# A change to a kernel

A Trainium2 kernel in raw Bass for eight cores. Each change is traced through the code before it is run; then its result is given, and at the end why.

## The inputs

From the reference program:

~~~python
kernel_name = 'mk_sandwich_d1_jaxref_2048_ee11a4'
def setup_inputs(seed: int = 0):
    np.random.seed(seed)
    _w = jnp.asarray
    def _L0_attn_setup():
        import jax, jax.numpy as jnp
        import numpy as np
        B, T, C = (4, 4096, 2048)
        def _scan_op(a, bb):
            g_i, v_i = a
            g_j, v_j = bb
            return (g_j * g_i, g_j * v_i + v_j)
        key = jax.random.key(seed)
        k1, k2 = jax.random.split(key)
        x = jax.random.normal(k1, (B, T, C), dtype=jnp.float32)
        W = jax.random.normal(k2, (2 * C, C), dtype=jnp.float32) * (1.0 / np.sqrt(C))
        b = jnp.zeros((2 * C,), dtype=jnp.float32)
        return {'x': x, 'W': W, 'b': b}
    _L0_attn_in = _L0_attn_setup()
    def _L0_ffn_setup():
        import jax, jax.numpy as jnp
        import numpy as np
        B, S, D, H = (8, 4096, 2048, 5120)
        def ternarize_weight(w):
            abs_mean = jnp.maximum(jnp.mean(jnp.abs(w)), 1e-05)
            thr = 0.7 * abs_mean
            one = jnp.ones((), dtype=w.dtype)
            q = jnp.where(w > thr, one, jnp.where(w < -thr, -one, jnp.zeros((), dtype=w.dtype)))
            return w + jax.lax.stop_gradient(q * abs_mean - w)
        key = jax.random.key(seed)
        k1, k2, k3 = jax.random.split(key, 3)
        x = jax.random.normal(k1, (B, S, D), dtype=jnp.float32)
        w_fc = jax.random.normal(k2, (H, D), dtype=jnp.float32) / np.sqrt(D).astype(np.float32)
        w_proj = jax.random.normal(k3, (D, H), dtype=jnp.float32) / np.sqrt(H).astype(np.float32)
        return {'x': x, 'w_fc': w_fc, 'w_proj': w_proj}
    _L0_ffn_in = _L0_ffn_setup()
    _d = {
        "L0_attn_x": _L0_attn_in["x"],
        "L0_attn_W": _L0_attn_in["W"],
        "L0_attn_b": _L0_attn_in["b"],
        "L0_ffn_w_fc": _L0_ffn_in["w_fc"],
        "L0_ffn_w_proj": _L0_ffn_in["w_proj"],
    }
    _x0 = _d["L0_attn_x"]
    _d["L0_attn_x"] = jax.random.normal(jax.random.fold_in(jax.random.key(seed), 1), (16, 2048, 2048), dtype=_x0.dtype)
    del _x0
    return _d
~~~

## The kernel

This version passes the check below. Parts that the changes do not touch are left out, as marked.

~~~python
import contextlib
import numpy as np
import concourse.bass as bass
import concourse.mybir as mybir
from concourse.bass_utils import run_bass_kernel_spmd
F32 = mybir.dt.float32
BF16 = mybir.dt.bfloat16
FP8 = mybir.dt.float8e4
AF = mybir.ActivationFunctionType
ALU = mybir.AluOpType
AX = mybir.AxisListType
T, C, D, H = 4096, 2048, 4096, 5120
SEQ = 2048
EPS = 1e-5
P = 128
KC = C // P
NP = C // P
CHA = 256
NA = T // CHA
TA = CHA // P
CHF = 512
NF = T // CHF
TF = CHF // P
HT = H // P
NCB = C // 512
HG = 2
NW = 5
NST = 4
NPC = 5
HH = HT // 2
NS = 14
NZ = 7
QDT = FP8
class Line:
    def __init__(self, sem):
        self.sem, self.n, self.todo, self.seen = sem, 0, [], {}
    def wait(self, *marks):
        for m in marks:
            if m is None:
                continue
            if isinstance(m, list):
                self.wait(*m)
                continue
            sem, v = m
            if self.seen.get(sem.name, 0) >= v:
                continue
            self.seen[sem.name] = v
            self.todo.append(lambda e, sem=sem, v=v: e.wait_ge(sem, v))
    def do(self, f, *marks):
        self.wait(*marks)
        self.n += 1
        sem = self.sem
        self.todo.append(lambda e: f(e).then_inc(sem, 1))
        return (sem, self.n)
    def quiet(self, f, *marks):
        self.wait(*marks)
        self.todo.append(f)
    def dma(self, slot, f, *marks):
        self.wait(*marks)
        slot.n += 16
        sem, n = slot.sem, slot.n
        self.todo.append(lambda e: f(e).then_inc(sem, 16))
        return (sem, n)
    def play(self, e):
        for f in self.todo:
            f(e)
class Slot:
    def __init__(self, sem):
        self.sem, self.n = sem, 0
class op:
    @staticmethod
    def activation(*a, **k):
        return lambda e: e.activation(*a, **k)
    @staticmethod
    def bn_aggr(*a, **k):
        return lambda e: e.bn_aggr(*a, **k)
    @staticmethod
    def bn_stats(*a, **k):
        return lambda e: e.bn_stats(*a, **k)
    @staticmethod
    def copy(*a, **k):
        return lambda e: e.copy(*a, **k)
    @staticmethod
    def dma_start(*a, **k):
        return lambda e: e.dma_start(*a, **k)
    @staticmethod
    def matmul(*a, **k):
        return lambda e: e.matmul(*a, **k)
    @staticmethod
    def memset(*a, **k):
        return lambda e: e.memset(*a, **k)
    @staticmethod
    def scalar_tensor_tensor(*a, **k):
        return lambda e: e.scalar_tensor_tensor(*a, **k)
    @staticmethod
    def tensor_copy(*a, **k):
        return lambda e: e.tensor_copy(*a, **k)
    @staticmethod
    def tensor_reduce(*a, **k):
        return lambda e: e.tensor_reduce(*a, **k)
    @staticmethod
    def tensor_scalar(*a, **k):
        return lambda e: e.tensor_scalar(*a, **k)
    @staticmethod
    def tensor_tensor(*a, **k):
        return lambda e: e.tensor_tensor(*a, **k)
    @staticmethod
    def tensor_tensor_scan(*a, **k):
        return lambda e: e.tensor_tensor_scan(*a, **k)
    @staticmethod
    def transpose(*a, **k):
        return lambda e: e.transpose(*a, **k)
def build_program():
    nc = bass.Bass("TRN2", target_bir_lowering=False)
    x_d = nc.dram_tensor("x", [T // P, P, C], F32, kind="ExternalInput").ap()
    w_d = nc.dram_tensor("W", [NP, 2, 2, P, 8 * P], F32, kind="ExternalInput").ap()
    bT_d = nc.dram_tensor("bT", [P, D // P], F32, kind="ExternalInput").ap()
    wfc_d = nc.dram_tensor("wfc", [HT, 2, P, 8 * P], F32, kind="ExternalInput").ap()
    wpj_d = nc.dram_tensor("wpj", [2, HH, 2, P, 2 * 512], F32, kind="ExternalInput").ap()
    id32_d = nc.dram_tensor("id32", [P, P], F32, kind="ExternalInput").ap()
    out_d = nc.dram_tensor("out", [T // P, P, C], F32, kind="ExternalOutput").ap()
    x1_d = nc.dram_tensor("x1_s", [T // P, P, C], F32).ap()
    qfc_d = nc.dram_tensor("qfc_s", [HT, P, KC * P], QDT).ap()
    xh_d = nc.dram_tensor("xh_s", [T // P, P, C], BF16).ap()
    w7_d = nc.dram_tensor("w7_s", [7, P, 2, HH, 512], QDT).ap()
    h_d = nc.dram_tensor("h_s", [T // P, P, HT * P], BF16).ap()
    est = contextlib.ExitStack()
    sem = lambda n: est.enter_context(nc.semaphore(n))
    slots = lambda n, k: [Slot(sem(f"{n}{i}")) for i in range(k)]
    with est:
        PE, DVE, ACT, POOL, SP = (Line(sem("s_" + n)) for n in ("pe", "dve", "act", "pool", "sp"))
        def sb(stack, n, s, d):
            return stack.enter_context(nc.sbuf_tensor(n, s, d))
        bT = sb(est, "bT_sb", [P, D // P], F32)
        id32 = sb(est, "id32_sb", [P, P], F32)
        mhalf = sb(est, "mhalf", [P, 1], F32)
        def columns(name, names, w):
            t = sb(est, name, [P, w * len(names)], F32)
            return {n: t[:, w * i:w * i + w] for i, n in enumerate(names)}
        amc = columns("amc", ("am_fc", "thr_fc", "nthr_fc", "am_pj", "thr_pj", "nthr_pj", "amsq_pj", "red"), 1)
        acc = sb(est, "acc", [P, 80], F32)
        st1 = sb(est, "st1", [P, 24], F32)
        st2 = sb(est, "st2", [P, 24], F32)
        st4 = [st1, st2]
        sm = columns("sm", ("mv1", "mv2", "mv3", "mv4"), 2)
        s1 = columns("s1", ("ve1", "rs1", "nm1", "ve2", "rs2", "ve3", "rs3", "nm3", "ve4", "rs4", "sc4", "bs4"), 1)
        nm2 = sb(est, "nm2", [P, T // P], F32)
        cm = contextlib.ExitStack()
        xin = sb(cm, "xin", [P, C], F32)
        xn = sb(cm, "xn", [P, C], BF16)
        slab = [sb(cm, f"slab{i}", [P, 1024], F32) for i in range(3)]
        xr = sb(cm, "xr", [P, C], F32)
        qst = [sb(cm, f"qst{i}", [P, 1024], QDT) for i in range(3)]
        xn3 = sb(cm, "xn3", [P, C], BF16)
        cm.close()
        cp = contextlib.ExitStack()
        xb = [sb(cp, f"xb{i}", [P, C // 2], F32) for i in range(2)]
        y = [sb(cp, f"y{i}", [P, C], F32) for i in range(2)]
        hs1 = sb(cp, "hs1", [P, HH, P], BF16)
        pc_b = [sb(cp, f"pc{i}", [P, HH, P], BF16) for i in range(3, NPC)]
        cp.close()
        cw = contextlib.ExitStack()
        sb(cw, "gap0", [P, 12 * 1024], FP8)
        xr2 = sb(cw, "xr2", [P, C], F32)
        sb(cw, "gap1", [P, 12 * 1024], FP8)
        NX = 4
        hTx = sb(cw, "hTx", [P, NX, CHA], F32)
        cw.close()
        cf = contextlib.ExitStack()
        wx1 = sb(cf, "wx1", [P, 4, 3, 1024], QDT)
        sb(cf, "gap2", [P, 12 * 1024], FP8)
        hst_b = [sb(cf, f"hst_b{i}", [P, TF, HG, P], BF16) for i in range(NST)]
        wx2 = sb(cf, "wx2", [P, 1, 3, 1024], QDT)
        cf.close()
        sb(est, "below", [P, 39 * 1024], FP8)
        psA = [est.enter_context(nc.psum_tensor(f"psA{i}", [P, 512], F32)) for i in range(4)]
        psB = est.enter_context(nc.psum_tensor("psB", [P, 2048], F32))
        bankA = [t[:, :] for t in psA]
        bankB = [psB[:, i * 512:(i + 1) * 512] for i in range(4)]
        ra = contextlib.ExitStack()
        wt = sb(ra, "wt", [P, NP, 2, KC * P], BF16)
        xnT = [sb(ra, f"xnT{i}", [P, KC, CHA], BF16) for i in range(2)]
        gt = [sb(ra, f"gt{i}", [P, CHA], F32) for i in range(2)]
        NHT = 21
        hTr = sb(ra, "hTr", [P, NHT, CHA], F32)
        ra.close()
        rf = contextlib.ExitStack()
        xn1T0 = sb(rf, "xn1T0", [P, KC, CHF], BF16)
        zb = [sb(rf, f"zb{i}", [P, CHF], F32) for i in range(NZ)]
        wq = sb(rf, "wq", [P, HT, KC * P], QDT)
        xn1T1 = sb(rf, "xn1T1", [P, KC, CHF], BF16)
        q4 = [sb(rf, f"q4_{i}", [P, 4, 512], QDT) for i in range(2)]
        q5 = [sb(rf, f"q5_{i}", [P, 5, 512], QDT) for i in range(2)]
        tx = sb(rf, "tx", [P, KC // 2, CHF // 2], BF16)
        wx0 = sb(rf, "wx0", [P, 9, 3, 1024], QDT)
        rf.close()
        xn1T = [xn1T0, xn1T1]
        wx = [t[:, g] for t, n in ((wx0, 9), (wx1, 4), (wx2, 1)) for g in range(n)]
        rh = contextlib.ExitStack()
        sb(rh, "gap3", [P, 126 * 1024], FP8)
        hst_a = [sb(rh, f"hst_a{i}", [P, TF, HG, P], BF16) for i in range(NST)]
        rh.close()
        rp = contextlib.ExitStack()
        pc = [sb(rp, f"pc{i}", [P, HH, P], BF16) for i in range(3)] + pc_b
        hs0 = sb(rp, "hs0", [P, HH, P], BF16)
        w7 = {}
        w7_half = lambda m, c: w7.__setitem__((m, c), sb(rp, f"w7_{m}{c}", [P, HH, 512], QDT))
        w7_half(6, 1)
        for m in (3, 4, 1, 2):
            w7_half(m, 0)
            w7_half(m, 1)
        w7_half(6, 0)
        sb(rp, "gap4", [P, 6 * 1024], FP8)
        for m in (5, 7):
            w7_half(m, 0)
            w7_half(m, 1)
        rp.close()
        hsum = [hs0, hs1]
        d_c = slots("d_c", 1)[0]
        d_xh = slots("d_xh", 1)[0]
        d_w = slots("d_slab", NW)
        d_xin = slots("d_xin", 1)[0]
        d_tr = slots("d_tr", 2)
        d_xr = slots("d_xr", 2)
        d_xb = slots("d_xb", 2)
        d_st = slots("d_st", 2)
        d_q7 = slots("d_q7", 2)
        d_q = slots("d_q", 3)
        d_wq = slots("d_wq", 10)
        d_wp = slots("d_wp", 7)
        d_hs = slots("d_hs", NST)
        d_pc = slots("d_pc", NPC)
        SP.dma(d_c, op.dma_start(out=bT[:, :], in_=bT_d[:, :]))
        t_const = SP.dma(d_c, op.dma_start(out=id32[:, :], in_=id32_d[:, :]))
        t_half = DVE.do(op.memset(mhalf[:, :], -0.5))
        ring = {"at": 0, "of": 4}
        bank_free = {("A", i): None for i in range(4)} | {("B", i): None for i in range(4)}
        wt_read = {}
        x1_mark = {}
        def next_bank():
            n = ring["at"] % ring["of"]
            ring["at"] += 1
            return ("AB"[n // 4], n % 4), (bankA + bankB)[n]
        xnT_mark = {k: [] for k in range(NA)}
        xnT_free = [None, None]
        xn1T_mark = {q: [] for q in range(NF)}
        xn1T_free = [None, None]
        free = {"xin": None, "xn": None, "nm1": None, "rs1": None, "rs2": None,
                "xn3": None, "nm3": None, "rs3": None, "xr": None, "rs4": None, "sc4": None, "bs4": None}
        def ln_stats(src, t_in):
            for j in range(4):
                t = DVE.do(op.bn_stats(st1[:, 6 * j:6 * j + 6], src[:, 512 * j:512 * j + 512]), t_in)
            t = DVE.do(op.bn_aggr(sm["mv1"][:, :], st1[:, :]), t, free["nm1"])
            t = DVE.do(op.tensor_scalar(out=s1["ve1"][:, :], in0=sm["mv1"][:, 1:2], scalar1=EPS,
                                        scalar2=None, op0=ALU.add), t)
            return POOL.do(op.tensor_tensor(out=s1["rs1"][:, :], in0=s1["ve1"][:, :], in1=mhalf[:, :],
                                            op=ALU.pow), t, t_half, free["rs1"])
        def ln_norm(src, t_rs):
            t = DVE.do(op.scalar_tensor_tensor(
                out=s1["nm1"][:, :], in0=sm["mv1"][:, 0:1], scalar=-1.0, in1=s1["rs1"][:, :],
                op0=ALU.mult, op1=ALU.mult), t_rs, free["rs1"])
            t = ACT.do(op.activation(out=xn[:, :], in_=src[:, :], func=AF.Identity,
                                     bias=s1["nm1"][:, :], scale=s1["rs1"][:, :]), t, free["xn"])
            free["nm1"] = free["rs1"] = t
            return t
        def ln_transpose(n, t):
            k, tt = divmod(n, TA)
            t = SP.dma(d_tr[k % 2], op.dma_start(out=xnT[k % 2][:, :, tt * P:(tt + 1) * P], in_=xn[:, :],
                                                 transpose=True), t, xnT_free[k % 2])
            free["xn"] = t
            xnT_mark[k].append(t)
        def ln_load(n):
            return SP.dma(d_xin, op.dma_start(out=xin[:, :], in_=x_d[n]), free["xin"])
        def rows():
            t_in = ln_load(TA)
            yield
            for n in range(TA, T // P):
                t = ln_stats(xin, t_in)
                yield
                t = ln_norm(xin, t)
                free["xin"] = t
                yield
                if n + 1 < T // P:
                    t_in = ln_load(n + 1)
                yield
                ln_transpose(n, t)
                yield
        xh_mark = {}
        def x3_load(q, tiles=range(TF)):
            for tt in tiles:
                n = q * TF + tt
                xn1T_mark[q].append(SP.dma(d_tr[q % 2], op.dma_start(
                    out=xn1T[q % 2][:, :, tt * P:(tt + 1) * P], in_=xh_d[n], transpose=True),
                    xh_mark[n], xn1T_free[q % 2]))
        qfc_mark = {}
        stage = [s[:, :] for s in slab] + [xr[:, 0:1024], xr[:, 1024:2048]]
        slab_free = [None] * NW
        q_free = [None] * 3
        nslab = [0]
        def slab_load(src, n=3):
            i = nslab[0] % n
            nslab[0] += 1
            t = SP.dma(d_w[i], op.dma_start(out=stage[i], in_=src), slab_free[i])
            return i, t
        acc_free, acc_end = [None], [None]
        phase = [""]
        half = [False]
        def abs_pass(srcs):
            phase[0] = "abs"
            ahead = []
            for n in range(len(srcs)):
                while len(ahead) < min(3, len(srcs) - n):
                    ahead.append(slab_load(srcs[n + len(ahead)]))
                i, t = ahead.pop(0)
                acc_end[0] = slab_free[i] = ACT.do(op.activation(out=stage[i], in_=stage[i], func=AF.Abs,
                                                    accum_out=acc[:, n:n + 1]), t, acc_free[0])
                yield
        def tern_pass(srcs, thr, nthr, dst, marks, share):
            phase[0] = "tern"
            ahead = []
            def lower(n, i, t):
                k = n % 3
                if share:
                    t = ACT.do(op.activation(out=qst[k][:, :], in_=stage[i], func=AF.Sign, scale=1.0 - 2.0 ** -24,
                                             bias=thr, saturate=False), t, q_free[k])
                return t
            def store(n, t):
                q_free[n % 3] = marks[n] = SP.dma(d_q[n % 3], op.dma_start(out=dst(n), in_=qst[n % 3][:, :]), t)
            low = done = None
            for n in range(len(srcs)):
                if done is not None:
                    store(n - 1, done)
                while len(ahead) < min(3, len(srcs) - n):
                    ahead.append(slab_load(srcs[n + len(ahead)]))
                i, t = ahead.pop(0)
                k = n % 3
                if share and low is not None:
                    t = DVE.do(op.scalar_tensor_tensor(
                        out=qst[k][:, :], in0=stage[i], scalar=thr, in1=qst[k][:, :],
                        op0=ALU.is_gt, op1=ALU.min, saturate=False), low)
                else:
                    t = DVE.do(op.tensor_scalar(
                        out=qst[k][:, :], in0=stage[i], scalar1=nthr, scalar2=-1.0,
                        op0=ALU.is_lt, op1=ALU.mult, saturate=False), t, q_free[k])
                    t = DVE.do(op.scalar_tensor_tensor(
                        out=qst[k][:, :], in0=stage[i], scalar=thr, in1=qst[k][:, :],
                        op0=ALU.is_gt, op1=ALU.add, saturate=False), t)
                slab_free[i] = done = t
                half[0] = True
                yield
                half[0] = False
                if ahead:
# ... lines 353 to 355 left out
        def mean_abs(n, am, thr, nthr):
# ... lines 357 to 359 left out
            ones = stage[0][:, 0:P]
            t = DVE.do(op.memset(ones, 1.0), slab_free[0])
            yield
            yield
            yield
            key, bank = next_bank()
            slab_free[0] = t = PE.do(op.matmul(bank[:, 0:1], ones, amc["red"][:, :], start=True, stop=True),
                                     t, bank_free[key])
            yield
# ... lines 369 to 377 left out
        def prep_fc():
            fcs = [wfc_d[ht, k] for ht in range(HT) for k in range(2)]
            yield from abs_pass(fcs)
            yield from mean_abs(80, "am_fc", "thr_fc", "nthr_fc")
            yield from tern_pass(fcs, amc["thr_fc"][:, :], amc["nthr_fc"][:, :],
                                 lambda n: qfc_d[n // 2][:, (n % 2) * 1024:(n % 2 + 1) * 1024], qfc_mark, True)
        q7_free = [[], []]
        q7_done = []
        def prep_pj(start):
# ... lines 387 to 395 left out
            def q4_half(n):
                return q4[(n // 2) % 2][:, 2 * (n % 2):2 * (n % 2) + 2, :].rearrange("p a n -> p (a n)")
            def lower(n, i, t):
                return ACT.do(op.activation(out=q4_half(n), in_=stage[i], func=AF.Sign, scale=1.0 - 2.0 ** -24,
                                            bias=amc["thr_pj"][:, :], saturate=False), t, *q7_free[(n // 2) % 2])
            def store(u, t):
                k, c, g = u % 2, u // HH, u % HH
                SP.dma(d_q7[k], op.dma_start(out=w7_d[0:2, :, c, g, :].rearrange("a p n -> p a n"),
                                             in_=q4[k][:, 0::3, :]), t)
                q7_free[k] = [SP.dma(d_q7[k], op.dma_start(
                    out=w7_d[2:7, :, c, g, :].rearrange("a p n -> p a n"), in_=q5[k][:, :, :]), t)]
            done = low = None
            for n in range(len(pjs)):
                if done is not None:
                    store(n // 2 - 1, done)
                    done = None
# ... lines 412 to 415 left out
                dst = q4_half(n)
                if low is None:
                    low = lower(n, i, t)
                t = DVE.do(op.scalar_tensor_tensor(
                    out=dst, in0=stage[i], scalar=amc["thr_pj"][:, :], in1=dst,
                    op0=ALU.is_gt, op1=ALU.min, saturate=False), low)
                slab_free[i] = t
                half[0] = True
                yield
                half[0] = False
# ... lines 426 to 439 left out
        w_ahead = []
        def w_prefetch(n, depth):
            while len(w_ahead) < min(depth, len(w_todo) - n):
                a = w_todo[n + len(w_ahead)]
                w_ahead.append(slab_load(w_d[a[0], a[1], a[2]], NW))
        def w_load():
            for n, (j, r, k) in enumerate(w_todo):
                w_prefetch(n, NW)
                i, t = w_ahead.pop(0)
                dst = wt[:, j, r, k * 1024:(k + 1) * 1024]
                if r == 0:
                    t = DVE.do(op.tensor_copy(out=dst, in_=stage[i]), t)
                else:
                    t = ACT.do(op.copy(out=dst, in_=stage[i]), t)
                slab_free[i] = t
                w_mark[j, r, k] = t
                if k == 1:
                    yield
        hT_mark = {}
        hT_free = [None] * (NHT + NX)
        gt_free = [None, None]
        gt_at, ngt = {}, [0]
        def hid(k, j):
            n = k * NP + j
            return NHT + n if n < NX else (n - NX) % NHT
        def hT(k, j, a, b):
            i = hid(k, j)
            return hTr[:, i, a:b] if i < NHT else hTx[:, i - NHT, a:b]
        def gemm1(k, j):
            key, bank = next_bank()
            PE.wait(bank_free[key], *xnT_mark[k])
            for role in range(2):
                if k == 0:
                    PE.wait(w_mark[j, role, 0], w_mark[j, role, 1])
                for ct in range(KC):
                    f = op.matmul(
                        bank[:, role * CHA:(role + 1) * CHA], wt[:, j, role, ct * P:(ct + 1) * P],
                        xnT[k % 2][:, ct, :], start=(ct == 0), stop=(ct == KC - 1))
                    if role == 1 and ct == KC - 1:
                        t = PE.do(f)
                    else:
                        PE.quiet(f)
            wt_read[j] = t
            if j == NP - 1:
                xnT_free[k % 2] = t
            return key, bank, t
        def scan(k, j, key, bank, t):
            n, i = ngt[0] % 2, hid(k, j)
            ngt[0] += 1
            if k % (SEQ // CHA) == 0:
                init, t0 = 0.0, None
            else:
                init, t0 = hT(k - 1, j, CHA - 1, CHA), hT_mark[k - 1, j]
            ACT.do(op.activation(out=gt[n][:, :], in_=bank[:, 0:CHA], func=AF.Sigmoid,
                                 bias=bT[:, j:j + 1]), t, t_const, gt_free[n])
            t = ACT.do(op.activation(out=hT(k, j, 0, CHA), in_=bank[:, CHA:2 * CHA], func=AF.Tanh,
                                     bias=bT[:, NP + j:NP + j + 1]), hT_free[i])
            bank_free[key] = t
            t = DVE.do(op.tensor_tensor_scan(
# ... lines 499 to 502 left out
        t_trans = {}
        def trans(k, tt, pairs):
            for j in pairs:
                i = hid(k, j)
                PE.wait(hT_mark[k, j], *(bank_free["B", b] for b in range(4)), t_const)
                t = PE.do(op.transpose(
                    psB[:, j * P:(j + 1) * P], hT(k, j, tt * P, (tt + 1) * P), id32[:, :]))
                t_trans[k, tt] = t
                if tt == TA - 1:
                    hT_free[i] = t
        class Back:
            def __init__(self, k):
                self.k, self.t, self.buf, self.t_x = k, {}, {}, {}
            def x(self, tt):
                row = self.k * TA + tt
                other = self.k == 0 and tt == 1
                self.buf[tt] = xr2 if other else xr
                before = slab_free[0:2] if other else [free["xr"], slab_free[3], slab_free[4]]
                self.t_x[tt] = POOL.dma(d_xr[other], op.dma_start(out=self.buf[tt][:, :], in_=x_d[row]), *before)
            def s(self, tt):
                for j in range(4):
                    tb = DVE.do(op.bn_stats(st2[:, 6 * j:6 * j + 6], psB[:, 512 * j:512 * j + 512]),
                                t_trans[self.k, tt])
                t = DVE.do(op.bn_aggr(sm["mv2"][:, :], st2[:, :]), tb)
                t = DVE.do(op.tensor_scalar(out=s1["ve2"][:, :], in0=sm["mv2"][:, 1:2], scalar1=EPS,
                                            scalar2=None, op0=ALU.add), t)
                self.t[tt] = POOL.do(op.tensor_tensor(out=s1["rs2"][:, :], in0=s1["ve2"][:, :], in1=mhalf[:, :],
                                                      op=ALU.pow), t, t_half, free["rs2"])
            def t_(self, tt):
                buf = self.buf[tt]
                row = self.k * TA + tt
                self.tn = DVE.do(op.scalar_tensor_tensor(
                    out=nm2[:, row:row + 1], in0=sm["mv2"][:, 0:1], scalar=-1.0, in1=s1["rs2"][:, :],
                    op0=ALU.mult, op1=ALU.mult), self.t[tt])
                t = DVE.do(op.scalar_tensor_tensor(
                    out=buf[:, :], in0=psB[:, :], scalar=s1["rs2"][:, :], in1=buf[:, :],
                    op0=ALU.mult, op1=ALU.add), self.t_x[tt])
                for b in range(4):
                    bank_free["B", b] = t
                free["rs2"] = self.t[tt] = t
                x1_mark[row] = POOL.dma(d_st[buf is xr2], op.dma_start(out=x1_d[row], in_=buf[:, :]), t)
            def s3(self, tt):
                for j in range(4):
                    t = DVE.do(op.bn_stats(st2[:, 6 * j:6 * j + 6], self.buf[tt][:, 512 * j:512 * j + 512]), self.t[tt])
                t = DVE.do(op.bn_aggr(sm["mv3"][:, :], st2[:, :]), t, free["nm3"])
                t = DVE.do(op.tensor_scalar(out=s1["ve3"][:, :], in0=sm["mv3"][:, 1:2], scalar1=EPS,
                                            scalar2=None, op0=ALU.add), t)
                self.t[tt] = POOL.do(op.tensor_tensor(out=s1["rs3"][:, :], in0=s1["ve3"][:, :], in1=mhalf[:, :],
                                                      op=ALU.pow), t, t_half, free["rs3"])
            def n3(self, tt):
                row, buf = self.k * TA + tt, self.buf[tt]
                t = DVE.do(op.scalar_tensor_tensor(
                    out=s1["nm3"][:, :], in0=sm["mv3"][:, 0:1], scalar=-1.0, in1=s1["rs3"][:, :],
                    op0=ALU.mult, op1=ALU.mult), self.t[tt], free["rs3"])
                t = ACT.do(op.activation(out=xn3[:, :], in_=buf[:, :], func=AF.Identity,
                                         bias=s1["nm3"][:, :], scale=s1["rs3"][:, :]), t, free["xn3"])
                free["nm3"] = free["rs3"] = t
                free["xn3"] = xh_mark[row] = POOL.dma(d_xh, op.dma_start(out=xh_d[row], in_=xn3[:, :]), t)
                if buf is xr2:
                    slab_free[0] = slab_free[1] = [x1_mark[row], t]
                else:
                    free["xr"] = [x1_mark[row], t]
        wq_mark = {}
        hst_free = [[] for _ in range(NST)]
# ... lines 567 to 571 left out
        def wq_load(g):
            wq_mark[g] = SP.dma(
                d_wq[g], op.dma_start(out=wq[:, 4 * g:4 * g + 4, :], in_=qfc_d[4 * g:4 * g + 4].rearrange("a p c -> p a c")),
                wt_read[4 + g], *(qfc_mark[8 * g + m] for m in range(8)))
        def z_next():
            i = nz[0] % NZ
            nz[0] += 1
            return i
        def hst_next():
            i = nhst[0] % NST
            nhst[0] += 1
            return i
        def hst_of(q, i):
            return (hst_b if q else hst_a)[i]
        def h_store(q, i, ht, t):
            m = POOL.dma(d_hs[i], op.dma_start(
                out=h_d[q * TF:(q + 1) * TF, :, ht * P:(ht + HG) * P].rearrange("a p c -> p a c"),
                in_=hst_of(q, i)[:, :, :, :].rearrange("p a s b -> p a (s b)")), t)
            hst_free[i] = [m]
            h_mark[q].append(m)
        at = {}
        def fc(q, ht):
            key, bank = next_bank()
            PE.wait(bank_free[key], wq_mark[ht // 4], *xn1T_mark[q])
            for ct in range(KC):
                f = op.matmul(bank, wq[:, ht, ct * P:(ct + 1) * P], xn1T[q % 2][:, ct, :],
                              start=(ct == 0), stop=(ct == KC - 1))
                if ct == KC - 1:
                    t = PE.do(f)
                else:
                    PE.quiet(f)
            fc_read[ht] = t
            z = z_next()
            t = ACT.do(op.activation(out=zb[z][:, :], in_=bank, func=AF.Relu, scale=amc["am_fc"][:, :]),
                       t, z_free[z])
            bank_free[key] = t
# ... lines 608 to 610 left out
            t = ACT.do(op.activation(out=hst_of(q, i)[:, :, ht % HG, :],
                                     in_=zb[z][:, :].rearrange("p (a b) -> p a b", a=TF),
                                     func=AF.Square), t, *hst_free[i])
            z_free[z] = t
            if ht % HG == HG - 1:
                h_store(q, i, ht - 1, t)
        K2, T2 = KC // 2, CHF // 2
        def wq_of(g, r, c):
            return wq[:, g + HH * (r - 1), (c - 1) * K2 * P:c * K2 * P]
        def wx_make(g, *marks):
            DVE.wait(wq_mark[g // 4], wq_mark[(g + HH) // 4], *marks)
            for n, (a, b) in enumerate((((1, 1), (2, 2)), ((1, 1), (1, 2)), ((2, 1), (2, 2)))):
                t = DVE.do(op.tensor_tensor(out=wx[g][:, n, :], in0=wq_of(g, *a), in1=wq_of(g, *b), op=ALU.add,
                                            saturate=False))
            wx_mark[g] = t
        def wx_place(g):
            DVE.do(op.tensor_tensor(out=wq_of(g, 1, 2), in0=wq_of(g, 1, 2), in1=wq_of(g, 2, 2), op=ALU.subtract,
                                    saturate=False), wx_mark[g], fc_read[g + HH])
            wx_mark[g] = DVE.do(op.tensor_tensor(out=wq_of(g, 2, 1), in0=wq_of(g, 1, 1), in1=wq_of(g, 2, 1),
                                                 op=ALU.subtract, saturate=False))
        def w_operand(g, m, ct):
            c = slice(ct * P, (ct + 1) * P)
            if m in (1, 5, 2):
                return wx[g][:, {1: 0, 5: 1, 2: 2}[m], c]
            return wq_of(g, *{3: (1, 1), 4: (2, 2), 7: (1, 2), 6: (2, 1)}[m])[:, c]
        def b_of(x, r, c):
            return x[:, (r - 1) * K2:r * K2, (c - 1) * T2:c * T2]
        t_mark = {}
        def t_make(q):
            x, o = xn1T[q % 2], xn1T[(q + 1) % 2]
            at["t"] = {3: b_of(o, 1, 1), 1: b_of(o, 1, 2), 7: b_of(o, 2, 1), 4: b_of(o, 2, 2), 6: tx[:, :, :],
                       5: b_of(x, 2, 2), 2: b_of(x, 1, 1)}
            DVE.wait(fc_read[HT - 1], st_end[0], *xn1T_mark[q])
            for m, a, b, o in ((3, (1, 2), (2, 2), ALU.subtract), (1, (1, 1), (2, 2), ALU.add),
                               (7, (2, 1), (2, 2), ALU.add), (4, (2, 1), (1, 1), ALU.subtract),
                               (6, (1, 1), (1, 2), ALU.add)):
                t_mark[q, m] = DVE.do(op.tensor_tensor(out=at["t"][m], in0=b_of(x, *a), in1=b_of(x, *b), op=o))
        def seven(q, g):
# ... lines 649 to 651 left out
            def put(r, c, bank, t):
                zi[r, c] = z = z_next()
                zm[r, c] = ACT.do(op.copy(out=zb[z][:, :], in_=bank), t, z_free[z])
                return zm[r, c]
            def add(r, c, bank, t, how="add"):
                z = zb[zi[r, c]][:, :]
                a, b, o = {"add": (z, bank, ALU.add), "sub": (z, bank, ALU.subtract), "rsub": (bank, z, ALU.subtract)}[how]
                zm[r, c] = DVE.do(op.tensor_tensor(out=z, in0=a, in1=b, op=o), t, zm[r, c])
                return zm[r, c]
            def finish(r, c):
                z, i = zi[r, c], hs[r]
                t = ACT.do(op.activation(out=zb[z][:, :], in_=zb[z][:, :], func=AF.Relu, scale=amc["am_fc"][:, :]),
                           zm[r, c])
                t = ACT.do(op.activation(
                    out=hst_of(q, i)[:, 2 * c - 2:2 * c, :, :].rearrange("p a s b -> p s a b"),
                    in_=zb[z][:, :].rearrange("p (s a b) -> p s a b", s=2, a=2), func=AF.Square), t, *hst_free[i])
                z_free[z] = t
                h_part[r] += 1
                if h_part[r] == 2:
                    h_store(q, i, g + HH * (r - 1), t)
            for m in (5, 2, 3, 1, 7, 4, 6):
                key, bank = next_bank()
                PE.wait(bank_free[key], t_mark.get((q, m)), wx_mark[g], wx_mark[g + 1])
                for s in range(2):
                    for ct in range(K2):
                        f = op.matmul(bank[:, s * T2:(s + 1) * T2], w_operand(g + s, m, ct), at["t"][m][:, ct, :],
                                      start=(ct == 0), stop=(ct == K2 - 1))
                        if s == 1 and ct == K2 - 1:
                            t = PE.do(f)
                        else:
                            PE.quiet(f)
                if m == 5:
# ... lines 684 to 707 left out
        NPR = T // P // 2
# ... lines 709 to 716 left out
        def w7_load(m, *marks):
            for c in range(2):
                w7_mark[m] = SP.dma(d_wp[m - 1], op.dma_start(out=w7[m, c][:, :, :], in_=w7_d[W7_AT[m]][:, c]),
                                    *marks, *q7_done)
        def a_load(p, r, c):
            i, marks = pc_free.pop(0)
            t = 2 * p + r - 1
            a_at[p, r, c] = i
            a_mark[p, r, c] = SP.dma(d_pc[i], op.dma_start(
                out=pc[i][:, :, :], in_=h_d[t][:, (c - 1) * HH * P:c * HH * P].rearrange("p (a b) -> p a b", a=HH)),
                *marks, *h_mark[t // TF])
        def a_of(p, rc):
            return pc[a_at[p, rc // 10, rc % 10]]
        def a_sum(p, m, a, b, o):
            i = nsum[0] % 2
            nsum[0] += 1
            t = DVE.do(op.tensor_tensor(out=hsum[i][:, :, :], in0=a_of(p, a)[:, :, :], in1=a_of(p, b)[:, :, :], op=o),
                       a_mark[p, a // 10, a % 10], a_mark[p, b // 10, b % 10], *s_free[i])
            s_mark[p, m] = (i, t)
            return t
        def product(p, m, use):
            raw = {3: 11, 4: 22}.get(m)
            if raw:
                lhs = a_of(p, raw)
                PE.wait(a_mark[p, raw // 10, raw % 10])
            else:
                i, t = s_mark[p, m]
                lhs = hsum[i]
                PE.wait(t)
            PE.wait(w7_mark[m])
            for c in range(2):
                key, bank = next_bank()
                PE.wait(bank_free[key])
                for ht in range(HH):
                    f = op.matmul(bank, lhs[:, ht, :], w7[m, c][:, ht, :], start=(ht == 0), stop=(ht == HH - 1))
                    if ht == HH - 1:
                        t = PE.do(f)
                    else:
                        PE.quiet(f)
                bank_free[key] = use(c, bank, t)
# ... lines 757 to 760 left out
        def y_at(r, h, c):
            return y[r - 1][:, ((h - 1) * 2 + c) * 512:((h - 1) * 2 + c + 1) * 512]
        def y_set(r, h, c, bank, t):
            y_mark[r, h, c] = ACT.do(op.copy(out=y_at(r, h, c), in_=bank), t, *y_free[r - 1])
            return y_mark[r, h, c]
        def y_add(r, h, c, bank, t, how="add", last=False):
            a, b, o = {"add": (bank, y_at(r, h, c), ALU.add), "sub": (y_at(r, h, c), bank, ALU.subtract),
                       "rsub": (bank, y_at(r, h, c), ALU.subtract)}[how]
            m = DVE.do(op.tensor_tensor(out=y_at(r, h, c), in0=a, in1=b, op=o), t, y_mark[r, h, c])
            y_mark[r, h, c] = m
            if last:
                n = (h - 1) * 2 + c
                y_mark[r, h, c] = DVE.do(op.bn_stats(st4[r - 1][:, 6 * n:6 * n + 6], y_at(r, h, c)), m, st4_free[r - 1])
            return m
        def use3(c, bank, t):
            y_set(1, 2, c, bank, t)
            return y_set(2, 2, c, bank, t)
        def use1(c, bank, t):
            m = y_set(1, 1, c, bank, t)
            DVE.wait(m)
            return y_add(2, 2, c, bank, t)
        def use5(c, bank, t):
            y_add(1, 2, c, bank, t, last=True)
            return y_add(1, 1, c, bank, t, "sub")
        def use7(c, bank, t):
            return y_add(1, 1, c, bank, t)
        def use4(c, bank, t):
            m = y_set(2, 1, c, bank, t)
            DVE.wait(m)
            return y_add(1, 1, c, bank, t, "sub", last=True)
        def use2(c, bank, t):
            y_add(2, 1, c, bank, t, "rsub", last=True)
            return y_add(2, 2, c, bank, t, "sub")
        def use6(c, bank, t):
            return y_add(2, 2, c, bank, t, last=True)
        def xb_load(t):
            for i in range(2):
                k = nxb[0] % 2
                nxb[0] += 1
                xb_mark[t, i] = SP.dma(d_xb[k], op.dma_start(out=xb[k][:, :], in_=x1_d[t][:, i * 1024:(i + 1) * 1024]),
                                       xb_free[k], x1_mark[t])
        def ln4(t, r, pieces):
            m = DVE.do(op.bn_aggr(sm["mv4"][:, :], st4[r - 1][:, :]), *(y_mark[r, h, c] for h in (1, 2) for c in (0, 1)),
                       free["bs4"])
            st4_free[r - 1] = m
            m = DVE.do(op.tensor_scalar(out=s1["ve4"][:, :], in0=sm["mv4"][:, 1:2],
                                        scalar1=amc["amsq_pj"][:, :], scalar2=EPS,
                                        op0=ALU.mult, op1=ALU.add), m)
            m = POOL.do(op.tensor_tensor(out=s1["rs4"][:, :], in0=s1["ve4"][:, :], in1=mhalf[:, :],
                                         op=ALU.pow), m, t_half, free["rs4"])
            m = DVE.do(op.tensor_scalar(out=s1["sc4"][:, :], in0=s1["rs4"][:, :],
                                        scalar1=amc["am_pj"][:, :], scalar2=None, op0=ALU.mult), m, free["sc4"])
            free["rs4"] = m
            mb = DVE.do(op.scalar_tensor_tensor(
                out=s1["bs4"][:, :], in0=sm["mv4"][:, 0:1], scalar=-1.0, in1=s1["sc4"][:, :],
                op0=ALU.mult, op1=ALU.mult), m, free["bs4"])
            mb = DVE.do(op.tensor_tensor(out=s1["bs4"][:, :], in0=s1["bs4"][:, :], in1=nm2[:, t:t + 1], op=ALU.add), mb)
            w = 1024 // pieces
            for i in range(2):
                x = xb[i]
                for j in range(pieces):
                    c = slice(j * w, (j + 1) * w)
                    cy = slice(i * 1024 + j * w, i * 1024 + (j + 1) * w)
                    m = ACT.do(op.activation(out=x[:, c], in_=x[:, c], func=AF.Identity,
                                             bias=s1["bs4"][:, :]), mb, xb_mark[t, i])
                    free["bs4"] = m
                    m = DVE.do(op.scalar_tensor_tensor(
                        out=x[:, c], in0=y[r - 1][:, cy], scalar=s1["sc4"][:, :], in1=x[:, c],
                        op0=ALU.mult, op1=ALU.add), m)
                    free["sc4"] = m
                    xb_free[i] = POOL.dma(d_st[i], op.dma_start(out=out_d[t][:, cy], in_=x[:, c]), m)
            y_free[r - 1] = [m]
        def pair(p):
            nxt = p + 1 < NPR
            m3 = product(p, 3, use3)
            if nxt:
                a_load(p + 1, 1, 1)
            a_sum(p, 5, 11, 12, ALU.add)
            product(p, 1, use1)
            xb_load(2 * p)
            t = a_sum(p, 7, 12, 22, ALU.subtract)
            pc_free.append((a_at[p, 1, 2], [t]))
            product(p, 5, use5)
            if nxt:
                a_load(p + 1, 2, 2)
            t2 = a_sum(p, 2, 21, 22, ALU.add)
            product(p, 7, use7)
            t = a_sum(p, 6, 21, 11, ALU.subtract)
            pc_free.append((a_at[p, 1, 1], [t, m3]))
            pc_free.append((a_at[p, 2, 1], [t]))
            m4 = product(p, 4, use4)
            pc_free.append((a_at[p, 2, 2], [m4, t2]))
            ln4(2 * p, 1, 1)
            if nxt:
                a_load(p + 1, 1, 2)
                a_load(p + 1, 2, 1)
            product(p, 2, use2)
            xb_load(2 * p + 1)
            if nxt:
                a_sum(p + 1, 1, 11, 22, ALU.add)
            product(p, 6, use6)
            ln4(2 * p + 1, 2, 1 if nxt else 2)
        def step(g, n=1):
            for _ in range(n):
                if g is None or next(g, "end") == "end":
                    return
        def drain(g):
            for _ in g:
                pass
        PREP = prep_fc()
        owed = [0.0]
        def prep_steps(g, rate):
            owed[0] += rate
            while owed[0] >= 1.0:
                owed[0] -= 1.0
                step(g)
        t_a = SP.dma(d_xin, op.dma_start(out=xin[:, :], in_=x_d[0]))
        t_b = SP.dma(d_xb[0], op.dma_start(out=xr[:, :], in_=x_d[1]))
        w_prefetch(0, 3)
        wl = w_load()
        free["xin"] = t_a = ln_norm(xin, ln_stats(xin, t_a))
        ln_transpose(0, t_a)
        slab_free[3] = slab_free[4] = t_b = ln_norm(xr, ln_stats(xr, t_b))
        step(wl, 1)
        ln_transpose(1, t_b)
        step(wl, 1)
        ROWS = rows()
        step(ROWS)
        BACK = {0: "x0", 2: "s0", 3: "t0", 4: "q0", 6: "n0", 7: "x1 s1", 10: "t1", 11: "q1", 13: "n1"}
        def back_do(back, parts):
            for p in parts.split():
                part = {"x": back.x, "s": back.s, "t": back.t_, "q": back.s3, "n": back.n3}[p[0]]
                part(int(p[1]))
        def back_slot(back, j):
            if j < 2:
                trans(back.k, 0, [13 + j])
            back_do(back, BACK.get(j, ""))
        def back_late(back, j):
            if j == 1:
                trans(back.k, 0, [15])
            if j == 5:
                trans(back.k, 1, range(NP))
        AHEAD = 9
        for j in range(NP):
            step(ROWS, {0: 2, 1: 2, 2: 2, 3: 2, 12: 1, 13: 1, 14: 1}.get(j, 0))
            step(wl, 2)
            if j >= 13:
                trans(0, 0, range(11) if j == 13 else [j - 3])
            scan(0, j, *gemm1(0, j))
            if j >= NP - AHEAD:
                scan(1, j - (NP - AHEAD), *gemm1(1, j - (NP - AHEAD)))
        back = Back(0)
        late = []
        for j in range(AHEAD, NP):
            n = j - AHEAD
            step(ROWS, {0: 2, 2: 2, 3: 1}.get(n, 0))
            if n == 0:
                trans(0, 0, [13, 14, 15])
            back_do(back, {0: "x0 x1", 1: "s0", 2: "t0", 3: "q0", 4: "s1 n0", 5: "t1", 6: "q1"}.get(n, ""))
            late.append((j, gemm1(1, j)))
            if n == 2:
                trans(0, 1, range(NP))
                free["xn3"] = t_trans[0, 1]
            if n >= 2:
                for m, g in late:
                    scan(1, m, *g)
                late = []
        q_free = [t_trans[0, 1]] * 3
        for k in range(2, NA):
            last = k == NA - 1
            for j in range(NP):
                if k == 2 and j == 0:
                    first, back = back, Back(1)
                    back_do(first, "n1")
                    trans(1, 0, range(13))
                back_slot(back, j)
                if j >= 13:
                    trans(k, 0, range(11) if j == 13 else [j - 3])
                if last:
                    if j == 4:
                        xn1T_free[0] = wt_read[1]
                        x3_load(0)
                elif j in (0, 2, 3, 4, 8, 10, 11, 12):
                    step(ROWS)
                twice = phase[0] == "tern" and j in (5, 9)
                if phase[0] != "tern":
                    step(PREP, (k, j) > (2, 0))
                elif j in (1, 5, 6, 9, 12, 13, 14, 15):
                    step(PREP)
                if last and j in (11, 13):
                    wq_load((j - 11) // 2)
                g = gemm1(k, j)
                back_late(back, j)
                scan(k, j, *g)
                if half[0]:
                    step(PREP)
                if twice:
                    step(PREP, 2)
            back = Back(k)
        drain(PREP)
        xn1T_free[1] = wt_read[NP - 1]
        PREP2 = prep_pj(wt_read[NP - 1])
        def prep_two(rate):
            prep_steps(PREP2, rate)
            if half[0]:
                step(PREP2)
        for ht in range(HT):
            if ht < NP:
# ... lines 969 to 982 left out
        q7_free[0] = q7_free[1] = [m for f in hst_free for m in f]
        hst_free = [[free["xr"]] + f for f in hst_free]
        ring["of"], ring["at"] = 8, 0
        plain = list(range(NS, HH)) + list(range(HH + NS, HT))
        FIRST = 2
        for q in range(1, NF):
# ... lines 989 to 997 left out
            for g in range(0, NS, 2):
                for n, _ in enumerate(seven(q, g)):
                    if not last and n < 6:
                        prep_two(0.34 if phase[0] == "abs" else 0.28)
            xn1T_free[(q + 1) % 2] = st_end[0]
            if last:
# ... lines 1004 to 1010 left out
            for n, ht in enumerate(plain[FIRST:]):
                if not last:
                    if n == 0:
                        x3_load(q + 1)
                    if n < 8:
                        prep_two(1.6 if phase[0] == "abs" else 0.97)
                elif n == 6:
                    w7_load(4, fc_read[HH - 1])
# ... lines 1019 to 1027 left out
        xb_free = [st_end[0], st_end[0]]
        y_free = [[st_end[0], *slab_free[:3]], [st_end[0], *slab_free[:3]]]
        a_sum(0, 1, 11, 22, ALU.add)
        for p in range(NPR):
            pair(p)
        for s in d_st:
            SP.wait((s.sem, s.n))
            POOL.wait((s.sem, s.n))
        with nc.Block() as block:
            @block.sync
            def _(e):
                SP.play(e)
            @block.tensor
            def _(e):
                PE.play(e)
            @block.vector
            def _(e):
                DVE.play(e)
            @block.scalar
            def _(e):
                ACT.play(e)
            @block.gpsimd
            def _(e):
                POOL.play(e)
    return nc
def kernel(L0_attn_x, L0_attn_W, L0_attn_b, L0_ffn_w_fc, L0_ffn_w_proj):
# ... lines 1054 to 1063 left out
    for i in range(8):
        xs = c(x[2 * i:2 * i + 2]).reshape(T // P, P, C)
        in_maps.append(dict(x=xs, W=Wl, bT=bT, wfc=wfcl, wpj=wpjl, id32=id32))
    res = run_bass_kernel_spmd(nc, in_maps, core_ids=list(range(8)))
    outs = [np.asarray(r["out"]).reshape(2, SEQ, C) for r in res.results]
    return np.concatenate(outs, axis=0)
~~~

## The check

Each version is built for the chip and then run in the instruction-level simulator with its race detector on. The run must end, and the outputs must be finite and agree with the reference within bounds. A version can fail by a data race, a semaphore race, a deadlock, NaN or inf, wrong values, a read of memory that it has not written, or a refusal by the build. The simulator fills memory that was never written with NaN and refuses most reads of bytes that still belong to an earlier tile.

## Change 1, to the kernel above

~~~diff
--- before.py
+++ after.py
@@ -184,6 +184,10 @@
         NHT = 21
         hTr = sb(ra, "hTr", [P, NHT, CHA], F32)
         ra.close()
+        rs = contextlib.ExitStack()
+        sb(rs, "gap5", [P, 146 * 1024], FP8)
+        xs = sb(rs, "xs", [P, C], F32)
+        rs.close()
         rf = contextlib.ExitStack()
         xn1T0 = sb(rf, "xn1T0", [P, KC, CHF], BF16)
         zb = [sb(rf, f"zb{i}", [P, CHF], F32) for i in range(NZ)]
@@ -255,20 +259,23 @@
                                         scalar2=None, op0=ALU.add), t)
             return POOL.do(op.tensor_tensor(out=s1["rs1"][:, :], in0=s1["ve1"][:, :], in1=mhalf[:, :],
                                             op=ALU.pow), t, t_half, free["rs1"])
-        def ln_norm(src, t_rs):
+        def ln_norm(src, t_rs, out=None):
             t = DVE.do(op.scalar_tensor_tensor(
                 out=s1["nm1"][:, :], in0=sm["mv1"][:, 0:1], scalar=-1.0, in1=s1["rs1"][:, :],
                 op0=ALU.mult, op1=ALU.mult), t_rs, free["rs1"])
-            t = ACT.do(op.activation(out=xn[:, :], in_=src[:, :], func=AF.Identity,
-                                     bias=s1["nm1"][:, :], scale=s1["rs1"][:, :]), t, free["xn"])
+            t = ACT.do(op.activation(out=(xn if out is None else out)[:, :], in_=src[:, :], func=AF.Identity,
+                                     bias=s1["nm1"][:, :], scale=s1["rs1"][:, :]), t, free["xn"] if out is None else None)
             free["nm1"] = free["rs1"] = t
             return t
-        def ln_transpose(n, t):
+        def ln_transpose(n, t, src=None):
             k, tt = divmod(n, TA)
-            t = SP.dma(d_tr[k % 2], op.dma_start(out=xnT[k % 2][:, :, tt * P:(tt + 1) * P], in_=xn[:, :],
-                                                 transpose=True), t, xnT_free[k % 2])
-            free["xn"] = t
+            t = SP.dma(d_tr[k % 2] if src is None else d_xb[1], op.dma_start(
+                out=xnT[k % 2][:, :, tt * P:(tt + 1) * P], in_=(xn if src is None else src)[:, :], transpose=True),
+                t, xnT_free[k % 2])
+            if src is None:
+                free["xn"] = t
             xnT_mark[k].append(t)
+            return t
         def ln_load(n):
             return SP.dma(d_xin, op.dma_start(out=xin[:, :], in_=x_d[n]), free["xin"])
         def rows():
@@ -875,15 +882,18 @@
                 owed[0] -= 1.0
                 step(g)
         t_a = SP.dma(d_xin, op.dma_start(out=xin[:, :], in_=x_d[0]))
-        t_b = SP.dma(d_xb[0], op.dma_start(out=xr[:, :], in_=x_d[1]))
-        w_prefetch(0, 3)
+        t_b = SP.dma(d_xb[0], op.dma_start(out=xs[:, :], in_=x_d[1]))
+        w_prefetch(0, NW)
         wl = w_load()
-        free["xin"] = t_a = ln_norm(xin, ln_stats(xin, t_a))
+        t_a = ln_stats(xin, t_a)
+        step(wl, 2)
+        free["xin"] = t_a = ln_norm(xin, t_a)
+        t_b = ln_stats(xs, t_b)
         ln_transpose(0, t_a)
-        slab_free[3] = slab_free[4] = t_b = ln_norm(xr, ln_stats(xr, t_b))
+        t_b = ln_norm(xs, t_b, xn3)
+        hT_free[0:8] = [t_b] * 8
         step(wl, 1)
-        ln_transpose(1, t_b)
-        step(wl, 1)
+        hT_free[NHT + 3] = ln_transpose(1, t_b, xn3)
         ROWS = rows()
         step(ROWS)
         BACK = {0: "x0", 2: "s0", 3: "t0", 4: "q0", 6: "n0", 7: "x1 s1", 10: "t1", 11: "q1", 13: "n1"}
~~~

### Trace

1. Hunks in order.
- Hunk 1: new stack `rs` with `gap5` (146 KiB) and `xs` [P, C] F32, an alias in the region of `ra`.
- Hunk 2: `ln_norm` gains `out` and skips `free["xn"]` when it is given. `ln_transpose` gains `src`, then counts on `d_xb[1]` instead of `d_tr[k % 2]`, leaves `free["xn"]` alone and returns its mark.
- Hunk 3: row 1 loads into `xs` instead of `xr` and is normalised into `xn3`. The prefetch goes from 3 to `NW` = 5. The `wl` steps change from 1+1 to 2+1. `slab_free[3]`, `slab_free[4]` are no longer set. `hT_free[0:8]` and `hT_free[NHT + 3]` are set.

2. Place of `xs`. `rs` opens after `ra.close()`, so both start at the same base. In `ra`: `wt` is 16×2×2048×2 B = 128 KiB, `xnT` 2×8 KiB ends at 144, `gt` 2×1 KiB ends at 146, `hTr` covers 146–167. `xs` covers 146–154 KiB, which is `hTr` slots 0–7. It lies inside the extent of `ra`, so the peak does not grow.

3. Who writes `hTr` 0–7 first? `hid` gives `NHT + n` for n < 4 and `(n - 4) % 21` otherwise, so slots 0–7 are first written by the Tanh of `scan(0, 4..11)`, which waits on `hT_free[i]`, now `t_b`, the ACT normalisation.
- Readers of `xs`: four `bn_stats` on DVE and that activation. The activation waits on the `nm1` write, which follows POOL's pow, `ve1`, `bn_aggr` and the last `bn_stats`.
- Writer of `xs`: `SP.dma(d_xb[0], ... out=xs ...)`, awaited by the `bn_stats` through `t_in`.
- After `t_b` nothing names `xs`, and each `hTr` slot is written before the scan or `trans` reads it. `hT_free[i]` closes the alias.

4. Layout of the low region, from the base in KiB. `cm`: `xin` 0–8, `xn` 8–12, `slab` 12–24, `xr` 24–32, `qst` 32–35, `xn3` 35–39. `cw`: `xr2` 12–20, `hTx` 32–36. `hTx` slot 3 is 35–36, the first KiB of `xn3`. Of the `cm` buffers, slots 0–2 overlay `qst` only.
- New order: ACT writes `xn3`, the SP transpose reads it with mark (`d_xb[1]`, 16), and the Tanh of `scan(0, 3)` has `hid` = 24 = `NHT + 3` and waits on that mark.
- The list is built as `[None] * (NHT + NX)`, 25 entries, before the prologue, and the slice assignment keeps its length.
- The next write under the name `xn3` is `n3(0)`, waiting on `free["xn3"] = t_trans[0, 1]`, the last PE transpose. That follows `hT_mark[0, 3]`, hence the Tanh, hence the DMA. The store of `hT_mark` is in left-out lines of `scan`. `gemm1(0, 0)` also has `PE.wait(..., *xnT_mark[k])` ahead of every PE instruction, which gives the same order from printed lines.

5. Shared statistics with the new interleave. Order as traced: stats(xin), W copies, norm(xin), stats(xs), norm(xs).
- `bn_aggr` for `xs` overwrites `mv1` and waits on `free["nm1"]` = `t_a`, set in `ln_norm` just before. `t_a` follows the DVE read of `mv1`.
- Does `bn_stats(xs)` overwrite `st1` while `bn_aggr(xin)` reads it? DVE has already waited on POOL's pow mark for the `nm1` write, and that mark follows `bn_aggr`.
- The pow for `xs` waits on `free["rs1"]` = `t_a`, the last reader of `rs1`. The `nm1` write waits on the same mark.
- The first `ln_stats` in `rows` sees `free["nm1"]` = `t_b`. All four hazards have an explicit wait.

6. Semaphore counts.
- `d_tr[0]`: row 0 takes it to 16. Row 1 now goes to `d_xb[1]`, 16. `xnT_mark[0]` = [(`d_tr0`, 16), (`d_xb1`, 16)], each met by one DMA only.
- Can another increment fill `d_tr0` ≥ 16? The next use is row 4 (k = 2), which waits on `xnT_free[0]`, the mark of `gemm1(0, 15)`. Counting ROWS steps: 1 before the loop, 8 at j = 0–3 finish rows 2 and 3, 3 at j = 12–14 stop before the transpose, which is traced at n = 0 of the next loop, after `xnT_free[0]` is set. Targets then run 32, 48, from `slot.n`.
- `d_xb[1]`: next used in `xb_load`, target 32, behind `xb_free` = `st_end[0]`, long after PE has waited for 16.
- Both transposes are issued from SP. The Trainium skill, DMA: Bandwidth & Descriptors, counts SP's transposes as one stream, so the two in flight together are not the corrupting case. They write columns 0–127 and 128–255 of `xnT[0]`. `xn3` is BF16 with the shape of `xn`, at a whole-KiB offset like `xn`.

7. The skipped `free["xn"]`. It stays at (`d_tr0`, 16). The next writer of `xn` is row 2's activation, which waits on it, and row 0's transpose is the only earlier reader. Row 3 waits on (`d_tr1`, 16), row 4 on (`d_tr1`, 32). `free["xin"]` = `t_a` still guards `ln_load(2)`.

8. Removed `slab_free[3] = slab_free[4] = t_b`. That wait protected row 1 in `xr`; row 1 no longer lives there. `w_prefetch(0, NW)` issues slabs 0–4 into stages 0–4 with all frees `None`, each on its own `d_w[i]`, value 16, and each is the first write of its stage.
- `w_load`, n = 0: five ahead, no load; pop stage 0; `slab_free[0]` set. n = 1: slab 5 into stage 0, waiting on that copy. n = 30: slab 34 into stage 4 after the copy of slab 29. The ring reuses a stage only after `slab_free[i]`.
- `Back.x` still waits on `slab_free[3]`, `slab_free[4]`, set by the copies.

9. `w_mark` availability. `w_todo` is left out. By the shape of `W`, [NP, 2, 2, …], there are 64 slabs and 32 yields at `k == 1`. The prologue now takes 3 steps instead of 2, and each j takes 2 more before `gemm1(0, j)`: 5 at j = 0, 19 at j = 7, and 33 at j = 15 is capped at 32, since `step` returns at "end". The count is never behind the old one, so every mark exists when it is looked up.

10. Queue order for a cycle.
- SP: bT, id32, xin, xs, slabs 0–4, slabs 5–7 (wait on copies 0–2), transpose 0 (waits `t_a`), slabs 8, 9 (copies 3, 4), transpose 1 (waits `t_b`), `ln_load(2)`.
- Copies 0–3 are traced before norm(xin) and need only slabs 0–3. `t_a` needs DVE `nm1`, behind copies 0 and 1, and POOL's pow; copies 2 and 3 are ahead of it on ACT.
- `t_b` is traced before copies 4, 5 and needs `xs`, `t_a` and the pow only. Copy 4 needs slab 4, copy 5 needs slab 5; both are issued before slab 9 blocks SP.
- Every wait names a mark traced earlier on its producer's queue, so no cycle forms.

11. Values. Row 1 gets the same normalisation into BF16 and lands in the same columns of `xnT[0]`. The residual is loaded separately from `x_d[row]` in `Back.x`.

12. Weighing. No step reached a fault. The riskiest new accesses are the two aliases: the Tanh write to `hTx` slot 3 over `xn3` while the transpose reads it, closed by `hT_free[NHT + 3] = ln_transpose(1, t_b, xn3)`, and the Tanh writes to `hTr` 0–7 over `xs`, closed by `hT_free[0:8] = [t_b] * 8`. The remaining risk is an allocation offset differing from the sums in steps 2 and 4, which could show as a race. The forecast is a pass.

Verdict before the run: it passes the check (chance of passing: 88 in 100).

### Result

The version passed the check.

## Why change 1 passed

A near version failed with a semaphore race:

~~~text
SemaphoreRace: PE (I-1542) waits for semaphore $113 d_tr0 >= 16, which can be met by SP (I-62) (incremented it to 16) and also by SP (I-67) (incremented it to 32): on hardware the wait may pass after either.
~~~

From that version to this one:

~~~diff
--- before.py
+++ after.py
@@ -270,7 +270,7 @@
         def ln_transpose(n, t, src=None):
             k, tt = divmod(n, TA)
-            t = SP.dma(d_tr[k % 2], op.dma_start(out=xnT[k % 2][:, :, tt * P:(tt + 1) * P],
-                                                 in_=(xn if src is None else src)[:, :], transpose=True),
-                       t, xnT_free[k % 2])
+            t = SP.dma(d_tr[k % 2] if src is None else d_xb[1], op.dma_start(
+                out=xnT[k % 2][:, :, tt * P:(tt + 1) * P], in_=(xn if src is None else src)[:, :], transpose=True),
+                t, xnT_free[k % 2])
             if src is None:
                 free["xn"] = t
~~~

The exposed place is the pair of prologue transposes into `xnT[0]`. In the original kernel both counted on `d_tr[0]`, but row 1's activation waited on `free["xn"]`, the first transpose's mark, so the second was issued only after 16 was reached. The change writes row 1 into `xn3` and drops that wait (`free["xn"] if out is None else None`), so both transposes can be in flight together.

The deciding rule is in the Trainium skill, DMA: Bandwidth & Descriptors: when two DMAs in flight share a semaphore, the later one's completions can fill the earlier one's count. The message agrees. In the near version both used `d_tr[k % 2]`, and PE (I-1542), likely `PE.wait(bank_free[key], *xnT_mark[k])` in `gemm1(0, 0)`, waits for `d_tr0 >= 16`. I-62 and I-67, likely the two transposes, can each meet that wait. PE's next wait is for 32.

The line `d_tr[k % 2] if src is None else d_xb[1]` gives each transpose its own semaphore with target 16. Row 4, the next user of `d_tr[0]`, waits on `xnT_free[0]`. The aliases are closed by `hT_free[0:8] = [t_b] * 8` and `hT_free[NHT + 3] = ln_transpose(1, t_b, xn3)`.

On a chip. No chip run of this version is shown, and a pass in the simulator leaves that open.

The trace in hindsight. Step 6 decided it: (`d_tr0`, 16) and (`d_xb1`, 16) are each met by one DMA. It did not say that dropping `free["xn"]` is what makes the separate semaphore necessary with these waits, and step 12 ranked only the aliases.

Step 9 is false in "33 at j = 15": 3 + 2×16 = 35; the count 33 is reached at j = 14. The cap at 32 still holds.

Steps 9 and 10 rested on the left-out `w_todo` order. Step 6's "next used in `xb_load`" assumed that no left-out line uses `d_xb[1]`. The run settles step 12's offset doubt for the simulator only: no race was reported.

To carry over. When a change gives a DMA its own source buffer and drops a buffer-free wait, check whether that wait also kept two DMAs on one semaphore from being in flight together. List every wait value on that semaphore and confirm that each increment the wait does not count is ordered after the wait or after the increments it counts.
